# A change to a kernel

A Trainium2 kernel in raw Bass. Each change is traced through the code before it is run; then its result is given, and at the end why.

## The inputs

The reference program's inputs, by name, type and shape:

~~~text
x: float32 [1354, 256]
adj: float32 [1354, 1354]
L0_gnn_Wq: float32 [256, 256]
L0_gnn_bq: float32 [256]
L0_gnn_Wk: float32 [256, 256]
L0_gnn_bk: float32 [256]
L0_gnn_Wv: float32 [256, 256]
L0_gnn_bv: float32 [256]
L1_gnn_W_sa: float32 [256, 256]
L1_gnn_a_sa: float32 [1, 512]
L1_gnn_W_gcnb: float32 [256, 256]
L1_gnn_b_gcnb: float32 [256]
L1_gnn_Wa: float32 [1, 512]
L1_gnn_ba: float32 [1]
L1_gnn_Wb: float32 [1, 512]
L1_gnn_bb: float32 [1]
L2_gnn_W: float32 [256, 256]
L2_gnn_b: float32 [256]
L3_gnn_W: float32 [256, 256]
L3_gnn_U: float32 [256, 256]
~~~

## The kernel

This version passes the check below. Parts that the changes do not touch are left out, as marked.

~~~python
from contextlib import ExitStack
import concourse.bass as bass
from concourse import mybir
ALU = mybir.AluOpType
ACT = mybir.ActivationFunctionType
AX_X = mybir.AxisListType.X
F32 = mybir.dt.float32
F32R = mybir.dt.float32r
BF16 = mybir.dt.bfloat16
P = 128
N = 1354
D = 256
C = D // P
NB = -(-N // P)
# ... lines 15 to 17 left out
BANK = 512
PER = BANK // P
NG = -(-NB // PER)
NT = NG * NB
# ... lines 22 to 27 stand in the diff
TINY = 2.0 ** -60
HALF_SCALE = 0.5 * D ** -0.5
def rows(b):
    return LAST if b == NB - 1 else P
# ... lines 32 to 35 left out
class Banks:
    def __init__(self, scores, shifts, moved, values, sums):
# ... lines 38 to 44 stand in the diff
ITEMS = ([("g", b) for b in range(8)] + [("h", b) for b in range(4)] + [("left", 0)] + [("h", b) for b in range(4, 8)]
         + [("left", 1)] + [("g", b) for b in range(8, NB)] + [("h", b) for b in range(8, NB)] + [("left", 2)])
def graph_layers_kernel(nc, x, adjT, wq, wk, wvT, wsa, wgcn, w2, w3, w3T, u3T, asa, cols, rws, eye, out):
    with ExitStack() as ctx:
        def sb(name, shape, dt=F32, home=ctx):
            return home.enter_context(nc.sbuf_tensor(name, shape, dt))
        def sem(name):
            return ctx.enter_context(nc.semaphore(name))
        def sems(name, n):
            return [sem(f"{name}{k}") for k in range(n)]
        def f(ap):
            return ap.bitcast(F32)
        x_sb = sb("x_sb", [P, NB, D])
# ... lines 58 to 64 stand in the diff
            v3 = sb("v3", [P, NB, D], F32, late)
            w_ring = sb("w_ring", [P, RING, BANK], F32, late)
            total = sb("total", [P, 2, BANK], F32, late)
# ... lines 68 to 77 stand in the diff
        gram = sb("gram", [P, C, D])
        rows_sb = sb("rows_sb", [P, 3 * D + 2])
# ... lines 80 to 97 left out
        ez = sb("ez", [P, NB, 2])
        ral = sb("ral", [P, NB, 2])
# ... lines 100 to 106 stand in the diff
        g = [t[:, :].rearrange("p (b w) -> p b w", w=W) for t in (big_hi, big_lo)]
        tT = [t[:, 0:C * N].rearrange("p (c n) -> p c n", c=C) for t in (mid_hi, mid_lo)]
        hb = [t[:, :].rearrange("p (b c n) -> p b c n", c=C, n=P) for t in (mid_hi, mid_lo)]
        at = [t[:, 0:RING * BANK].rearrange("p (r n) -> p r n", r=RING) for t in (mid_hi, mid_lo)]
        def staged(k):
            return s_sb[:, k, :].rearrange("p (c n) -> p c n", c=C)
        w3T_sb, u3T_sb, uw, wq_sb, wk_sb = (staged(k) for k in (8, 9, 10, 11, 12))
        bq_rep = s_sb[:, 14, 0:C * P].rearrange("p (c n) -> p c n", c=C)
        left = s_sb[:, 0:3, :]
        t2 = s_sb[:, 3:7, :].rearrange("p (u h) (b d) -> p u (h b) d", u=2, d=D)
        vb = m_sb[:, :, :].rearrange("p u (h d) -> p (u h) d", d=D)
        bv_row, b2_row, bg_row, bab = rows_sb[:, 0:D], rows_sb[:, D:2 * D], rows_sb[:, 2 * D:3 * D], rows_sb[:, 3 * D:]
# ... lines 119 to 124 stand in the diff
            return t[0:rows(n % NB), n % RING, 0:CW[n // NB]]
        def adj_tile(n):
            gi, j = n // NB, n % NB
            return adjT_sb[0:rows(j), j, gi * BANK:gi * BANK + CW[gi]]
# ... lines 129 to 134 left out
        ps = ctx.enter_context(nc.psum_tensor("ps", [P, 8, BANK], F32))
# ... lines 136 to 139 left out
        cols_in, ident_in, w_in, wv_in, lw_in, row_in = (sem(n) for n in ("cols_in", "ident_in", "w_in", "wv_in", "lw_in",
                                                                          "row_in"))
        wsa_in, wg_in, w2_in, w3_in, asa_in = (sem(n) for n in ("wsa_in", "wg_in", "w2_in", "w3_in", "asa_in"))
        x_in, a_in = sems("x_in", NG), sems("a_in", 6)
        out_sent, pads_set, consts_set, prep_v = sem("out_sent"), sem("pads_set"), sem("consts_set"), sem("prep_v")
        gq_mm, rcol_mm, bcol_mm, uw_mm, gram_mm = (sem(n) for n in ("gq_mm", "rcol_mm", "bcol_mm", "uw_mm", "gram_mm"))
        rcol_set, bqk_set, uw_set, gram_set, wlr_set, wext_set = (
            sem(n) for n in ("rcol_set", "bqk_set", "uw_set", "gram_set", "wlr_set", "wext_set"))
        whi, wlo = sems("whi", 7), sems("wlo", 7)
        st, mv, veps, rstd, ln = (sem(n) for n in ("st", "mv", "veps", "rstd", "ln"))
        zd, zt, hhi, hlo = (sem(n) for n in ("zd", "zt", "hhi", "hlo"))
        x_add = sems("x_add", 4)
        t_mm, t_hi, t_lo = sems("t_mm", 2), sems("t_hi", 2), sems("t_lo", 2)
        v_mm, vhi, vlo = sems("v_mm", 2), sems("vhi", 2), sem("vlo")
# ... lines 154 to 163 stand in the diff
        ahi, alo, alo_odd, xb_mm, xa_mm = sem("ahi"), sem("alo"), sem("alo_odd"), sem("xb_mm"), sem("xa_mm")
        summed, masked, leaky_done, e_hi, e_f, e_lo = (
            sem(n) for n in ("summed", "masked", "leaky_done", "e_hi", "e_f", "e_lo"))
        zz_set, zz_max, t2_set, ez_set, al_set, ral_set, t2_scaled = (
            sem(n) for n in ("zz_set", "zz_max", "t2_set", "ez_set", "al_set", "ral_set", "t2_scaled"))
        rs_set, rsi_set, sal_set, joined, th_set = (sem(n) for n in ("rs_set", "rsi_set", "sal_set", "joined", "th_set"))
        p2_mm, biased, h2hi, h2lo, mask2, agg2 = (sem(n) for n in ("p2_mm", "biased", "h2hi", "h2lo", "mask2", "agg2"))
        eye_add, w_set, tot_add, tot_mm = sem("eye_add"), sem("w_set"), sem("tot_add"), sem("tot_mm")
        def wait(eng, s, value):
            if value > 0:
                eng.wait_ge(s, value)
# ... lines 175 to 180 left out
        def _(sp):
            def weight(dst, src, signal):
                sp.dma_start(dst, src.rearrange("(c p) n -> p c n", p=P)).then_inc(signal, 16)
# ... lines 184 to 186 left out
            def adj_part(gi, j0, j1, signal):
                at_ = slice(gi * BANK, gi * BANK + CW[gi])
                sp.dma_start(adjT_sb[:, j0:j1, at_], adjT[:, j0:j1, at_]).then_inc(signal, 16)
            sp.dma_start(cols_sb[:, :, :], cols).then_inc(cols_in, 16)
            x_part(0, 4, x_in[0])
# ... lines 192 to 212 stand in the diff
            sp.wait_ge(wlo[2], 1)
            weight(raw_a[:, :, 0:D], w2, w2_in)
            sp.wait_ge(wlo[3], 1)
            weight(raw_b[:, :, 0:D], w3, w3_in)
# ... lines 217 to 221 left out
        def _(pool):
# ... lines 223 to 226 left out
            def norm(layer, gi):
                b0, b1 = blocks(gi)[0], last_of(gi)
                pool.wait_ge(mv, NB * layer + b1)
                pool.tensor_scalar(mr_all[:, b0:b1, 1], mr_all[:, b0:b1, 1], EPS, None, ALU.add)
                pool.tensor_scalar(mr_all[:, b0:b1, 0], mr_all[:, b0:b1, 0], -1.0, None, ALU.mult).then_inc(veps, 1)
                pool.wait_ge(veps, NG * layer + gi + 1)
                pool.tensor_tensor(mr_all[:, b0:b1, 1], mr_all[:, b0:b1, 1], mhalf[:, 0:1].broadcast_to((P, b1 - b0)),
                                   ALU.pow).then_inc(rstd, 1)
# ... lines 235 to 245 stand in the diff
                                   ALU.add).then_inc(bv_add, 1)
            for gi in range(NG):
                norm(0, gi)
# ... lines 249 to 260 stand in the diff
                pool.tensor_scalar(right[:, b0:b1], sx[:, b0:b1, 0], TINY, None, ALU.mult).then_inc(right_set, 1)
                pool.tensor_tensor(ext[:, b0:b1, :], sx[:, b0:b1, 2:4], bab.unsqueeze(1).broadcast_to((P, b1 - b0, 2)),
                                   ALU.add).then_inc(right_set, 1)
            def adj_lo(n):
                pool.wait_ge(ahi, n + 1)
                wait(pool, xb_mm, n - 2)
                pool.tensor_tensor(ring(at[1], n), adj_tile(n), f(ring(at[0], n)), ALU.subtract).then_inc(alo_odd, 1)
            def plus_half(b):
                pool.wait_ge(zd, NB + b + 1)
                pool.tensor_scalar(x_sb[0:rows(b), b, :], x_sb[0:rows(b), b, :], 0.5, None, ALU.add).then_inc(half_add, 1)
# ... lines 271 to 293 left out
            def plus_eye(b):
                r, n = rows(b), (b // PER) * NB + b
                pool.wait_ge(mask2, n + 1)
                pool.tensor_tensor(adjT_sb[0:r, b, b * P:b * P + r], adjT_sb[0:r, b, b * P:b * P + r], ident[0:r, 0:r],
                                   ALU.add).then_inc(eye_add, 1)
# ... lines 299 to 305 left out
            norm(3, 0)
            for b in range(4, 8):
                plus_eye(b)
            norm(3, 1)
# ... lines 310 to 317 stand in the diff
                act.activation(dst, src, ACT.Copy, scale=scale).then_inc(whi[k], 1)
            def z(b, layer):
                act.wait_ge(ln, NG * layer + b // PER + 1)
                wait(act, zt, NB * layer + b - 3)
                act.activation(z_buf[:, b % 4, :], x_sb[:, b, :], ACT.Identity, bias=mr_all[:, b, 0:1],
                               scale=mr_all[:, b, 1:2]).then_inc(zd, 1)
            def h_hi(b, layer):
                act.wait_ge(zt, NB * layer + b + 1)
                if layer == 1 and b == 0:
                    act.wait_ge(s_mm[0], NT)
                if layer == 2 and b == 0:
                    act.wait_ge(xb_mm, NT)
                act.activation(h_block(b, layer)[0], turned(b, layer)[:, :, 0:rows(b)], ACT.Relu).then_inc(hhi, 1)
            def t_hi_part(gi, a):
                for m, bank in enumerate((B3 if a else B0).moved):
                    dst = tT[0][:, m, gi * BANK:gi * BANK + CW[gi]]
                    act.wait_ge(t_mm[a], 2 * gi + m + 1)
                    if a:
                        act.activation(dst, ps[:, bank, 0:CW[gi]], ACT.Copy, scale=TINY).then_inc(t_hi[a], 1)
                    else:
                        act.activation(dst, ps[:, bank, 0:CW[gi]], ACT.Identity, bias=bqk[:, m:m + 1]).then_inc(t_hi[a], 1)
            def values(b, a):
                bank = (B3 if a else B0).values[b % 2]
                act.wait_ge(v_mm[a], b + 1)
                dst = v3[0:rows(b), b, :] if a else v_hi[0:rows(b), b, 0:D]
                act.activation(dst, ps[0:rows(b), bank, 0:D], ACT.Copy).then_inc(vhi[a], 1)
            def exps(n):
                act.wait_ge(s_sub[0], n + 1)
# ... lines 346 to 402 stand in the diff
                    values(s + 2, 0)
                if s + 7 < NB:
                    z(s + 7, 0)
                if s == 6:
# ... lines 407 to 420 stand in the diff
                    act.wait_ge(t_mm[0], 2 * NG)
# ... lines 422 to 575 left out
            for s in range(NB):
# ... lines 577 to 589 left out
                if s == 10:
                    values(9, 1)
                    values(10, 1)
            def exp3(n):
                gi, j = n // NB, n % NB
# ... lines 595 to 605 stand in the diff
            def split_lo(k, dst, src, hi, scale=None):
                dve.wait_ge(whi[k], 1)
                if scale is None:
                    dve.tensor_tensor(dst, src, f(hi), ALU.subtract).then_inc(wlo[k], 1)
                else:
                    dve.scalar_tensor_tensor(out=dst, in0=src, scalar=scale, in1=f(hi), op0=ALU.mult,
                                             op1=ALU.subtract).then_inc(wlo[k], 1)
# ... lines 613 to 620 left out
            def h_lo(b, layer):
                hi, lo = h_block(b, layer)
                dve.wait_ge(hhi, NB * layer + b + 1)
                dve.scalar_tensor_tensor(out=lo, in0=turned(b, layer)[:, :, 0:rows(b)], scalar=0.0, in1=f(hi), op0=ALU.max,
                                         op1=ALU.subtract).then_inc(hlo, 1)
            def t_lo_part(gi, a):
                for m, bank in enumerate((B3 if a else B0).moved):
                    at_ = slice(gi * BANK, gi * BANK + CW[gi])
                    dve.wait_ge(t_hi[a], 2 * gi + m + 1)
                    if a:
                        dve.scalar_tensor_tensor(out=tT[1][:, m, at_], in0=ps[:, bank, 0:CW[gi]], scalar=TINY,
                                                 in1=f(tT[0][:, m, at_]), op0=ALU.mult, op1=ALU.subtract).then_inc(
                                                     t_lo[a], 1)
                    else:
                        dve.scalar_tensor_tensor(out=tT[1][:, m, at_], in0=ps[:, bank, 0:CW[gi]], scalar=bqk[:, m:m + 1],
                                                 in1=f(tT[0][:, m, at_]), op0=ALU.add, op1=ALU.subtract).then_inc(
                                                     t_lo[a], 1)
            def values_lo(b):
                r, bank = rows(b), B0.values[b % 2]
                dve.wait_ge(vhi[0], b + 1)
                dve.tensor_scalar(r_all[0:r, b:b + 1], ps[0:r, bank, D:D + 1], bqc[0:r, 0:1], None, ALU.add)
                dve.tensor_tensor(v_lo[0:r, b, 0:D], ps[0:r, bank, 0:D], f(v_hi[0:r, b, 0:D]), ALU.subtract).then_inc(vlo, 1)
            def add(n):
                gi, j = n // NB, n % NB
                dve.wait_ge(a_in[(0 if j < 3 else 1 if j < 6 else 2 if j < 9 else 3) if gi == 0 else 3 + gi], 16)
                dve.wait_ge(s_mm[0], n + 1)
                wait(dve, plo, n - SLOTS + 1)
                if n == 8:
                    dve.wait_ge(gram_mm, 1)
                if n == 11:
                    dve.wait_ge(bcol_mm, 1)
                dve.tensor_tensor(slot(n), ps[0:rows(j), B0.scores[n % 2], 0:CW[gi]], adj_tile(n),
                                  ALU.add).then_inc(s_add[0], 1)
            def top(gi, a, op):
# ... lines 655 to 660 left out
                if a == 0:
                    r = r_all[:, gi * PER:gi * PER + k]
                    dve.wait_ge(mx_red[0], gi + 1)
                    dve.tensor_tensor(mxr[:, gi % 2, 0:k], mxr[:, gi % 2, 0:k], r, ALU.add).then_inc(mx_sum, 1)
                    dve.wait_ge(mx_sum, gi + 1)
                    dve.tensor_tensor(mx[:, gi % 2, 0:k], mxr[:, gi % 2, 0:k], r, ALU.subtract).then_inc(mx_set[0], 1)
            def running(n, a, op):
                gi, j = n // NB, n % NB
# ... lines 669 to 693 stand in the diff
                for b in blocks(gi):
                    r, bank = rows(b), B0.sums[b % PER]
                    dve.reciprocal(rinv[0:r, b:b + 1], ps[0:r, bank, D:D + 1]).then_inc(rinv_set[0], 1)
                for b in blocks(gi):
                    r, bank = rows(b), B0.sums[b % PER]
                    dve.wait_ge(rinv_set[0], b + 1)
# ... lines 700 to 721 stand in the diff
            dve.wait_ge(cols_in, 16)
# ... lines 723 to 726 left out
            def first_stats(gi):
                dve.wait_ge(x_in[gi], 32 if gi == NG - 1 else 16)
                for b in blocks(gi):
                    stats(b, 0)
                for b in blocks(gi):
                    aggr(b, 0)
            first_stats(0)
# ... lines 734 to 770 stand in the diff
                        dve.tensor_tensor_reduce(z_junk, raw_a[:, c, 0:D], asa_sb[:, 1 - s, :], 1.0, 0.0, ALU.mult, ALU.add,
# ... lines 772 to 798 stand in the diff
                    split_lo(3, wb_lo[:, :, :], raw_b[:, :, :], wb_hi[:, :, :])
# ... lines 800 to 804 left out
                if 38 <= s < 42:
                    h_lo(s - 38, 1)
# ... lines 807 to 815 stand in the diff
                wait(dve, xb_mm, n - 2)
                dve.tensor_tensor(ring(at[1], n), adj_tile(n), f(ring(at[0], n)), ALU.subtract).then_inc(alo, 1)
            def mask(n):
                dve.wait_ge(summed, n + 1)
                dve.scalar_tensor_tensor(out=sum1(n), in0=adj_tile(n), scalar=0.0, in1=sum1(n), op0=ALU.is_equal,
                                         op1=ALU.add).then_inc(masked, 1)
# ... lines 822 to 825 left out
            def e_lo_part(n):
                dve.wait_ge(e_f, n + 1)
                wait(dve, xa_mm, n - 2)
# ... lines 829 to 991 left out
            def add3(n):
                gi, j = n // NB, n % NB
                dve.wait_ge(s_mm[1], n + 1)
# ... lines 995 to 1016 stand in the diff
                for b in blocks(gi):
                    r, bank = rows(b), B3.shifts[gi % 2]
                    dve.reciprocal(rinv[0:r, b:b + 1], ps[0:r, bank, b % PER:b % PER + 1]).then_inc(rinv_set[1], 1)
                for b in blocks(gi):
                    r, bank = rows(b), B3.sums[b % PER]
                    dve.wait_ge(rinv_set[1], b + 1)
                    dve.scalar_tensor_tensor(out=x_sb[0:r, b, :], in0=ps[0:r, bank, 0:D], scalar=rinv[0:r, b:b + 1],
                                             in1=x_sb[0:r, b, :], op0=ALU.mult, op1=ALU.add).then_inc(x_add[3], 1)
# ... lines 1025 to 1041 left out
            for s in range(NB, NT + LAG - 1):
                for gi in range(NG):
                    if s == NB * gi + 12:
                        top(gi, 1, ALU.min)
                    if gi < 2 and s == NB * gi + 26:
# ... lines 1047 to 1055 stand in the diff
        def _(pe):
            def turn(b, layer):
                pe.wait_ge(zd, NB * layer + b + 1)
                wait(pe, hlo, NB * layer + turned_before(b, layer) if turned_before(b, layer) else 0)
# ... lines 1060 to 1062 left out
            def weight_product(bank, lhsT, rhs):
                for m in range(C):
                    for c in range(C):
                        ins = pe.matmul(ps[:, bank, m * D:(m + 1) * D], lhsT[:, c, m * P:(m + 1) * P], rhs[:, c, :],
                                        start=(c == 0), stop=(c == C - 1))
                return ins
# ... lines 1069 to 1080 left out
            def values(b, a):
                layer = 3 if a else 0
                bank = (B3 if a else B0).values[b % 2]
                pe.wait_ge(hlo, NB * layer + b + 1)
                if a:
                    wait(pe, vhi[1], b - 1)
                else:
                    wait(pe, vlo, b - 1)
                n = D if a else W
                project(ps[0:rows(b), bank, 0:n], b, layer, (wb_hi, wb_lo), n).then_inc(v_mm[a], 1)
            def make_t(gi, a):
                layer = 3 if a else 0
                pe.wait_ge(hlo, NB * layer + last_of(gi))
                for m, bank in enumerate((B3 if a else B0).moved):
                    wait(pe, t_lo[a], 2 * (gi - 1) + m + 1)
                    at_ = slice(gi * BANK, gi * BANK + CW[gi])
                    for c in range(C):
                        ins = products(pe, ps[:, bank, 0:CW[gi]],
                                       (wa_hi[:, c, m * P:(m + 1) * P], wa_lo[:, c, m * P:(m + 1) * P]),
                                       (hT[0][:, c, at_], hT[1][:, c, at_]), c == 0, c == C - 1)
                    ins.then_inc(t_mm[a], 1)
            def score(n, a):
                gi, j = n // NB, n % NB
                banks, layer = (B3, 3) if a else (B0, 0)
                pe.wait_ge(t_lo[a], 2 * gi + 2)
                pe.wait_ge(hlo, NB * layer + (max(j + 1, 8) if a else j + 1))
                wait(pe, s_add[a], n - 1)
                at_, mine = slice(gi * BANK, gi * BANK + CW[gi]), slice(j * P, j * P + rows(j))
                for c in range(C):
                    ins = products(pe, ps[0:rows(j), banks.scores[n % 2], 0:CW[gi]],
                                   (hT[0][:, c, mine], hT[1][:, c, mine]), (tT[0][:, c, at_], tT[1][:, c, at_]),
                                   c == 0, c == C - 1)
                ins.then_inc(s_mm[a], 1)
            def turn_max(gi, a):
# ... lines 1115 to 1121 stand in the diff
                    k = b % PER
                    ins = pe.transpose(ps[:, bank, k * P:(k + 1) * P], m_sb[:, gi % 2, k * P:(k + 1) * P], ident[:, :])
                ins.then_inc(mt_mm[a], 1)
            def spread_max(gi, a):
# ... lines 1126 to 1131 left out
                ins.then_inc(mb_mm[a], 1)
            def weighted(n, banks, left_, right_, cols_, before_lo):
                gi, j = n // NB, n % NB
                k = rows(j)
                for b in blocks(gi):
                    mine = slice((b % PER) * P, (b % PER) * P + rows(b))
# ... lines 1138 to 1141 left out
                for b in blocks(gi):
                    mine = slice((b % PER) * P, (b % PER) * P + rows(b))
# ... lines 1144 to 1146 left out
            def aggregate0(n):
                gi = n // NB
                pe.wait_ge(phi, n + 1)
                if n == 0:
                    pe.wait_ge(hlo, NB)
                    pe.wait_ge(vlo, NB)
                    pe.wait_ge(t_lo[0], 2 * NG)
# ... lines 1154 to 1159 stand in the diff
            weight_column(6, wq_sb, bk_col).then_inc(rcol_mm, 1)
            pe.wait_ge(ident_in, 16)
# ... lines 1162 to 1166 left out
                ins = pe.matmul(ps[:, 5, C:C + 1], bq_rep[:, c, :], bk_col[:, c:c + 1],
                                start=(c == 0), stop=(c == C - 1))
# ... lines 1169 to 1206 stand in the diff
                        pe.wait_ge(h1lo, b_ + 1)
# ... lines 1208 to 1214 stand in the diff
                bank = item("g", b)
# ... lines 1216 to 1228 left out
            for s in range(NB, NT + LAG):
# ... lines 1230 to 1233 left out
                for gi in range(NG):
                    if s == NB * gi + 11:
                        turn_max(gi, 0)
# ... lines 1237 to 1243 stand in the diff
                if 38 <= s < 42:
# ... lines 1245 to 1262 left out
            def aggregate_a(n):
# ... lines 1264 to 1272 left out
                weighted(n, XA_BANKS, (p_hi, p_lo), (v_hi, v_lo), W, lambda: pe.wait_ge(e_lo, n + 1)).then_inc(xa_mm, 1)
# ... lines 1274 to 1284 left out
            lay_left(1)
# ... lines 1286 to 1291 stand in the diff
            turn(10, 1)
# ... lines 1293 to 1326 left out
            def aggregate2(n):
# ... lines 1328 to 1339 left out
                for b in blocks(gi):
                    mine = slice((b % PER) * P, (b % PER) * P + rows(b))
# ... lines 1342 to 1373 left out
            def aggregate3(n):
                gi, j = n // NB, n % NB
                k = rows(j)
                pe.wait_ge(w_set, n + 1)
# ... lines 1378 to 1380 left out
                if n % NB == 0:
                    wait(pe, x_add[3], last_of(gi - 1) if gi else 0)
                for b in blocks(gi):
                    mine = slice((b % PER) * P, (b % PER) * P + rows(b))
                    ins = pe.matmul(ps[0:rows(b), B3.sums[b % PER], 0:D], w_ring[0:k, n % RING, mine], v3[0:k, j, :],
                                    start=(j == 0), stop=(j == NB - 1))
# ... lines 1387 to 1393 stand in the diff
                                    total[:, gi % 2, k * P:k * P + rows(b)], ones[:, :], start=True, stop=True)
                ins.then_inc(tot_mm, 1)
            for s in range(NT + LAG):
# ... lines 1397 to 1455 left out
~~~

## The check

Each version is built for the chip and then run in the instruction-level simulator with its race detector on. The run must end, and the outputs must be finite and agree with the reference within bounds. A version can fail by a data race, a semaphore race, a deadlock, NaN or inf, wrong values, a read of memory that it has not written, or a refusal by the build. The simulator fills memory that was never written with NaN and refuses most reads of bytes that still belong to an earlier tile.

## Change 1, to the kernel above

~~~diff
--- before.py
+++ after.py
@@ -22,6 +22,7 @@
 CW = [min(BANK, N - g * BANK) for g in range(NG)]
 LAG = 15
 SLOTS = 15
+SLOTS3 = 18
 RING = 3
 LEAD = 8
 EPS = 1e-5
@@ -38,7 +39,7 @@
         self.scores, self.shifts, self.moved, self.values, self.sums = scores, shifts, moved, values, sums
 B0 = Banks([0, 1], [2, 3], [3, 7], [6, 5], [4, 5, 6, 7])
 B3 = Banks([4, 5], [6, 7], [6, 7], [1, 2], [0, 1, 2, 3])
-TURNED = [[2, 4] * 5 + [2], [3, 7] * 4 + [3, 3, 3], [7, 3] * 4 + [7, 6, 7], [3, 4] * 4 + [3, 0, 3]]
+TURNED = [[2, 4] * 5 + [2], [3, 7] * 4 + [3, 2, 3], [7, 3] * 4 + [7, 6, 7], [3, 4] * 4 + [3, 0, 3]]
 XB_BANKS, XA_BANKS = [4, 5, 6, 7], [0, 1, 2, 3]
 P2_BANKS = [4, 5]
 G2_BANKS = [[0, 1, 2, 3], [4, 5, 6, 7], [0, 1, 2]]
@@ -58,7 +59,9 @@
         adjT_sb = sb("adjT_sb", [P, NB, N])
         big_hi, big_lo = sb("big_hi", [P, NB * W], F32R), sb("big_lo", [P, NB * W], F32R)
         mid_hi, mid_lo = sb("mid_hi", [P, NB * C * P], F32R), sb("mid_lo", [P, NB * C * P], F32R)
-        p_hi, p_lo = sb("p_hi", [P, RING, BANK], F32R), sb("p_lo", [P, RING, BANK], F32R)
+        with ExitStack() as early:
+            p_hi, p_lo = sb("p_hi", [P, RING, BANK], F32R, early), sb("p_lo", [P, RING, BANK], F32R, early)
+        more = sb("more", [P, 2 * RING, BANK])
         with ExitStack() as early:
             v_hi, v_lo = sb("v_hi", [P, NB, W], F32R, early), sb("v_lo", [P, NB, W], F32R, early)
         with ExitStack() as late:
@@ -68,10 +71,9 @@
         sb("v_home", [P, 2 * NB * W])
         with ExitStack() as early:
             asa_sb = sb("asa_sb", [P, 2, D], F32, early)
-        nz = sb("nz", [P, 2, BANK], BF16)
+        nz = sb("nz", [P, N + 2], BF16)
         s_sb = sb("s_sb", [P, SLOTS, BANK])
         m_sb = sb("m_sb", [P, 2, BANK])
-        mb_sb = sb("mb_sb", [P, BANK])
         wa_hi, wa_lo = sb("wa_hi", [P, C, WA], F32R), sb("wa_lo", [P, C, WA], F32R)
         wb_hi, wb_lo = sb("wb_hi", [P, C, W], F32R), sb("wb_lo", [P, C, W], F32R)
         raw_a, raw_b = sb("raw_a", [P, C, WA]), sb("raw_b", [P, C, W])
@@ -100,7 +102,6 @@
         rs1 = sb("rs1", [P, NB])
         rsi = sb("rsi", [P, NB])
         sal = sb("sal", [P, NB])
-        degp = sb("degp", [P, NB, NG])
         deg = sb("deg", [P, NB])
         rdeg = sb("rdeg", [P, NB])
         hT = [t[:, 0:C * N].rearrange("p (c n) -> p c n", c=C) for t in (big_hi, big_lo)]
@@ -119,6 +120,9 @@
         bq_col, bk_col = cols_sb[:, 0, :], cols_sb[:, 1, :]
         def slot(n):
             return s_sb[0:rows(n % NB), n % SLOTS, 0:CW[n // NB]]
+        def slot3(n):
+            k = n % SLOTS3
+            return (s_sb[:, k, :] if k < SLOTS else more[:, k - SLOTS, :])[0:rows(n % NB), 0:CW[n // NB]]
         def sum1(n):
             return s_sb[0:rows(n % NB), 9 + n % 6, 0:CW[n // NB]]
         def ring(t, n):
@@ -154,10 +158,10 @@
         s_mm, s_add, s_max, s_sub = sems("s_mm", 2), sems("s_add", 2), sems("s_max", 2), sems("s_sub", 2)
         mt_mm, mx_red, mx_sum, mx_set, mb_mm = (sems("mt_mm", 2), sems("mx_red", 2), sem("mx_sum"), sems("mx_set", 2),
                                                 sems("mb_mm", 2))
-        mb_set = sems("mb_set", 2)
         phi, pf, plo, agg = sem("phi"), sems("pf", 2), sem("plo"), sems("agg", 2)
         bv_add, rinv_set = sem("bv_add"), sems("rinv_set", 2)
-        nz_set, nz_sum, deg_sum, rdeg_set = sem("nz_set"), sem("nz_sum"), sem("deg_sum"), sem("rdeg_set")
+        idle_set = sem("idle_set")
+        nz_set, nz_sum, rdeg_set = sem("nz_set"), sem("nz_sum"), sem("rdeg_set")
         g_mm, ghi, glo, h_mm, h1hi, h1lo, sx_set = (
             sem(n) for n in ("g_mm", "ghi", "glo", "h_mm", "h1hi", "h1lo", "sx_set"))
         left_mm, left_set, right_set, half_add = sem("left_mm"), sem("left_set"), sem("right_set"), sem("half_add")
@@ -192,21 +196,21 @@
             weight(wq_sb, wq, w_in)
             weight(wk_sb, wk, w_in)
             sp.dma_start(ident[:, :], eye).then_inc(ident_in, 16)
+            weight(w3T_sb, w3T, lw_in)
+            weight(u3T_sb, u3T, lw_in)
             x_part(4, 8, x_in[1])
             weight(raw_b[:, :, 0:D], wvT, wv_in)
             x_part(8, NB - 1, x_in[2])
             sp.wait_ge(pads_set, 1)
             sp.dma_start(x_sb[0:LAST, NB - 1, :], x[(NB - 1) * P:N, :]).then_inc(x_in[2], 16)
             adj_part(0, 0, 3, a_in[0])
-            weight(w3T_sb, w3T, lw_in)
-            weight(u3T_sb, u3T, lw_in)
             adj_part(0, 3, 6, a_in[1])
             adj_part(0, 6, 9, a_in[2])
             adj_part(0, 9, NB, a_in[3])
             sp.dma_start(rows_sb[:, :], rws.partition_broadcast(P)).then_inc(row_in, 16)
-            adj_part(1, 0, NB, a_in[4])
             weight(raw_a[:, :, 0:D], wsa, wsa_in)
             sp.dma_start(asa_sb[:, :, :], asa.partition_broadcast(P)).then_inc(asa_in, 16)
+            adj_part(1, 0, NB, a_in[4])
             adj_part(2, 0, NB, a_in[5])
             sp.wait_ge(wlo[1], 1)
             weight(raw_b[:, :, 0:D], wgcn, wg_in)
@@ -235,11 +239,6 @@
                 pool.wait_ge(rstd, NG * layer + gi + 1)
                 pool.tensor_tensor(mr_all[:, b0:b1, 0], mr_all[:, b0:b1, 0], mr_all[:, b0:b1, 1],
                                    ALU.mult).then_inc(ln, 1)
-            def shift(n, a):
-                gi, j = n // NB, n % NB
-                pool.wait_ge(mb_set[a], gi + 1)
-                pool.wait_ge(s_max[a], 10 * (gi + 1))
-                pool.tensor_tensor(slot(n), slot(n), mb_sb[0:rows(j), 0:CW[gi]], ALU.subtract).then_inc(s_sub[a], 1)
             def add_bv(b):
                 pool.wait_ge(zd, b + 1)
                 pool.tensor_tensor(x_sb[0:rows(b), b, :], x_sb[0:rows(b), b, :], bv_row[0:rows(b), :],
@@ -249,12 +248,8 @@
             pool.wait_ge(row_in, 16)
             for b in range(NB):
                 add_bv(b)
-            for n in range(NT):
-                shift(n, 0)
-                if n == 19:
-                    norm(1, 0)
-                if n == 30:
-                    norm(1, 1)
+            norm(1, 0)
+            norm(1, 1)
             def sides(gi):
                 b0, b1 = blocks(gi)[0], last_of(gi)
                 pool.wait_ge(sx_set, b1)
@@ -310,8 +305,15 @@
             for b in range(8, NB):
                 plus_eye(b)
             norm(3, 2)
+            def add_total(n):
+                gi, j = n // NB, n % NB
+                pool.wait_ge(w_set, n + 1)
+                if j:
+                    wait(pool, tot_add, 10 * gi + j - 1)
+                    r = total[0:rows(j), gi % 2, 0:CW[gi]]
+                    pool.tensor_tensor(r, r, slot3(n), ALU.add).then_inc(tot_add, 1)
             for n in range(NT):
-                shift(n, 1)
+                add_total(n)
         @block.scalar
         def _(act):
             def split(k, dst, src, scale=1.0):
@@ -346,57 +348,49 @@
                 wait(act, agg[0], n - 2)
                 act.activation(ring(p_hi, n), slot(n), ACT.Exp, scale=2.0).then_inc(phi, 1)
                 act.activation(slot(n), slot(n), ACT.Exp, scale=2.0).then_inc(pf[0], 1)
-            def copy_max(gi, a):
-                bank = (B3 if a else B0).shifts[gi % 2]
-                act.wait_ge(mb_mm[a], gi + 1)
-                wait(act, s_sub[a], NB * gi)
-                act.activation(mb_sb[:, 0:CW[gi]], ps[:, bank, 0:CW[gi]], ACT.Copy).then_inc(mb_set[a], 1)
             def degree(k):
-                u = nz[0:rows(k % NB), k % 2, 0:CW[k // NB]]
+                u = nz[0:rows(k), 0:N]
                 act.wait_ge(nz_set, k + 1)
-                act.activation(u, u, ACT.Copy, accum_out=degp[0:rows(k % NB), k % NB, k // NB:k // NB + 1]).then_inc(
-                    nz_sum, 1)
+                act.activation(u, u, ACT.Copy, accum_out=deg[0:rows(k), k:k + 1]).then_inc(nz_sum, 1)
             def g_hi(b):
                 act.wait_ge(g_mm, b + 1)
-                bank = ITEMS.index(("g", b)) % 3
+                bank = ITEMS.index(("g", b)) % 2
                 act.activation(g[0][0:rows(b), b, :], ps[0:rows(b), bank, 0:W], ACT.Copy).then_inc(ghi, 1)
             def h1_hi(b):
                 act.wait_ge(h_mm, b + 1)
-                bank = ITEMS.index(("h", b)) % 3
+                bank = ITEMS.index(("h", b)) % 2
                 act.activation(sx[0:rows(b), b, :], ps[0:rows(b), bank, D:WA], ACT.Copy).then_inc(sx_set, 1)
                 act.activation(v_hi[0:rows(b), b, 0:D], ps[0:rows(b), bank, 0:D], ACT.Copy).then_inc(h1hi, 1)
             def lay_left(gi):
                 act.wait_ge(left_mm, gi + 1)
-                bank = ITEMS.index(("left", gi)) % 3
+                bank = ITEMS.index(("left", gi)) % 2
                 act.activation(left[:, gi, 0:CW[gi]], ps[:, bank, 0:CW[gi]], ACT.Copy, scale=TINY).then_inc(left_set, 1)
             z(0, 0)
             z(1, 0)
-            h_hi(0, 0)
-            z(2, 0)
-            h_hi(1, 0)
-            z(3, 0)
             act.wait_ge(gq_mm, 1)
             split(0, wa_hi[:, :, 0:D], ps[:, 3, :].rearrange("p (c n) -> p c n", c=C), HALF_SCALE)
+            z(2, 0)
+            h_hi(0, 0)
+            z(3, 0)
+            h_hi(1, 0)
             h_hi(2, 0)
             h_hi(3, 0)
+            act.wait_ge(uw_mm, 1)
+            act.activation(uw, ps[:, 1, :].rearrange("p (c n) -> p c n", c=C), ACT.Copy).then_inc(uw_set, 1)
+            z(4, 0)
             act.wait_ge(wv_in, 16)
             act.wait_ge(rcol_set, 1)
             split(1, wb_hi[:, :, :], raw_b[:, :, :])
-            z(4, 0)
-            z(5, 0)
-            h_hi(4, 0)
-            values(0, 0)
             act.wait_ge(bqk_set, 1)
             t_hi_part(0, 0)
+            act.wait_ge(gram_mm, 1)
+            act.activation(gram[:, :, :], ps[:, 0, :].rearrange("p (c n) -> p c n", c=C), ACT.Copy).then_inc(gram_set, 1)
+            h_hi(4, 0)
+            z(5, 0)
+            values(0, 0)
             values(1, 0)
-            act.wait_ge(uw_mm, 1)
-            act.activation(uw, ps[:, 7, :].rearrange("p (c n) -> p c n", c=C), ACT.Copy).then_inc(uw_set, 1)
             z(6, 0)
             for s in range(NB):
-                if s == 2:
-                    act.wait_ge(gram_mm, 1)
-                    act.activation(gram[:, :, :], ps[:, 1, :].rearrange("p (c n) -> p c n", c=C),
-                                   ACT.Copy).then_inc(gram_set, 1)
                 if 1 <= s and s + 4 < NB:
                     h_hi(s + 4, 0)
                 if s + 2 < NB:
@@ -407,14 +401,13 @@
                     t_hi_part(1, 0)
                 if s == 9:
                     t_hi_part(2, 0)
+                if 6 <= s:
+                    degree(s - 6)
             for s in range(NB, NT + 13):
-                if s - NB < NT:
-                    degree(s - NB)
-                for gi in range(NG):
-                    if s == NB * gi + 13:
-                        copy_max(gi, 0)
                 if s >= 13:
                     exps(s - 13)
+                if 6 <= s < NB + 6:
+                    degree(s - 6)
                 if s == 14:
                     act.wait_ge(wext_set, 1)
                     act.wait_ge(wsa_in, 16)
@@ -595,11 +588,9 @@
                 act.wait_ge(s_sub[1], n + 1)
                 if j == 0:
                     wait(act, tot_mm, gi - 1)
-                    act.activation(total[0:rows(j), gi % 2, 0:CW[gi]], slot(n), ACT.Exp, scale=-1.0 / TINY)
-                act.activation(slot(n), slot(n), ACT.Exp, scale=-1.0 / TINY).then_inc(pf[1], 1)
+                    act.activation(total[0:rows(j), gi % 2, 0:CW[gi]], slot3(n), ACT.Exp, scale=-1.0 / TINY)
+                act.activation(slot3(n), slot3(n), ACT.Exp, scale=-1.0 / TINY).then_inc(pf[1], 1)
             for n in range(NT):
-                if n % NB == 0:
-                    copy_max(n // NB, 1)
                 exp3(n)
         @block.vector
         def _(dve):
@@ -669,25 +660,30 @@
                 if j == 0:
                     return
                 dve.wait_ge(s_add[a], n + 1)
-                m = m_sb[0:rows(j), gi % 2, 0:CW[gi]]
+                m, mine = m_sb[0:rows(j), gi % 2, 0:CW[gi]], slot3 if a else slot
                 if j == 1:
                     wait(dve, mt_mm[a], gi - 1)
-                    dve.tensor_tensor(m, slot(n - 1), slot(n), op).then_inc(s_max[a], 1)
+                    dve.tensor_tensor(m, mine(n - 1), mine(n), op).then_inc(s_max[a], 1)
                 else:
                     dve.wait_ge(s_max[a], 10 * gi + j - 1)
-                    dve.tensor_tensor(m, m, slot(n), op).then_inc(s_max[a], 1)
+                    dve.tensor_tensor(m, m, mine(n), op).then_inc(s_max[a], 1)
+            def shift(n, a):
+                gi, j = n // NB, n % NB
+                bank, mine = (B3 if a else B0).shifts[gi % 2], slot3 if a else slot
+                dve.wait_ge(mb_mm[a], gi + 1)
+                dve.wait_ge(s_max[a], 10 * (gi + 1))
+                dve.tensor_tensor(mine(n), mine(n), ps[0:rows(j), bank, 0:CW[gi]], ALU.subtract).then_inc(s_sub[a], 1)
             def weights_lo(n):
                 dve.wait_ge(pf[0], n + 1)
                 wait(dve, agg[0], n - 2)
                 dve.tensor_tensor(ring(p_lo, n), slot(n), f(ring(p_hi, n)), ALU.subtract).then_inc(plo, 1)
             def nonzero(k):
-                wait(dve, nz_sum, k - 1)
+                wait(dve, nz_sum, k)
                 if k == 0:
                     dve.wait_ge(wext_set, 1)
-                if k in (0, 11, 22):
-                    dve.wait_ge(a_in[3 if k == 0 else 3 + k // NB], 16)
-                dve.tensor_scalar(nz[0:rows(k % NB), k % 2, 0:CW[k // NB]], adj_tile(k), 0.0, None,
-                                  ALU.not_equal).then_inc(nz_set, 1)
+                    for part in a_in:
+                        dve.wait_ge(part, 16)
+                dve.tensor_scalar(nz[0:rows(k), 0:N], adjT_sb[0:rows(k), k, :], 0.0, None, ALU.not_equal).then_inc(nz_set, 1)
             def add_out(gi):
                 dve.wait_ge(agg[0], NB * (gi + 1))
                 dve.wait_ge(bv_add, NB)
@@ -700,22 +696,22 @@
                     dve.scalar_tensor_tensor(out=x_sb[0:r, b, :], in0=ps[0:r, bank, 0:D], scalar=rinv[0:r, b:b + 1],
                                              in1=x_sb[0:r, b, :], op0=ALU.mult, op1=ALU.add).then_inc(x_add[0], 1)
             def g_lo(b):
-                r, bank = rows(b), ITEMS.index(("g", b)) % 3
+                r, bank = rows(b), ITEMS.index(("g", b)) % 2
                 dve.wait_ge(ghi, b + 1)
                 dve.tensor_tensor(g[1][0:r, b, :], ps[0:r, bank, 0:W], f(g[0][0:r, b, :]), ALU.subtract).then_inc(glo, 1)
             def h1_lo(b):
-                r, bank = rows(b), ITEMS.index(("h", b)) % 3
+                r, bank = rows(b), ITEMS.index(("h", b)) % 2
                 dve.wait_ge(h1hi, b + 1)
                 dve.tensor_tensor(v_lo[0:r, b, 0:D], ps[0:r, bank, 0:D], f(v_hi[0:r, b, 0:D]),
                                   ALU.subtract).then_inc(h1lo, 1)
+            dve.memset(m_sb[:, :, :], 0.0).then_inc(idle_set, 1)
             dve.memset(f(v_hi[:, :, D:D + 1]), 1.0)
             dve.memset(f(v_hi[:, :, D + 1:W]), 0.0)
             dve.memset(f(v_lo[:, :, D:W]), 0.0)
             dve.memset(raw_b[:, :, D + 1:W], 0.0)
             dve.memset(ones[:, :], 1.0)
-            dve.memset(degp[:, :, :], 1.0)
+            dve.memset(deg[:, :], 1.0)
             dve.memset(r_all[:, :], 0.0)
-            dve.memset(m_sb[:, 0, CW[2]:BANK], 0.0)
             dve.memset(sx[:, :, :], 0.0)
             dve.memset(zz[:, :, :], 0.0)
             dve.memset(rs1[:, :], 1.0)
@@ -734,37 +730,28 @@
             first_stats(1)
             dve.wait_ge(gq_mm, 1)
             split_lo(0, wa_lo[:, :, 0:D], ps[:, 3, :].rearrange("p (c n) -> p c n", c=C), wa_hi[:, :, 0:D], HALF_SCALE)
-            h_lo(0, 0)
             dve.wait_ge(rcol_mm, 1)
             dve.tensor_scalar(raw_b[:, :, D:D + 1], ps[:, 6, 0:C].unsqueeze(2), HALF_SCALE, None,
                               ALU.mult).then_inc(rcol_set, 1)
-            h_lo(1, 0)
-            first_stats(2)
+            h_lo(0, 0)
             dve.wait_ge(bcol_mm, 1)
             dve.tensor_scalar(bqk[:, :], ps[:, 5, 0:C], HALF_SCALE, None, ALU.mult)
             dve.tensor_scalar(bqc[:, :], ps[:, 5, C:C + 1], HALF_SCALE, None, ALU.mult).then_inc(bqk_set, 1)
+            h_lo(1, 0)
             h_lo(2, 0)
             h_lo(3, 0)
+            first_stats(2)
             split_lo(1, wb_lo[:, :, :], raw_b[:, :, :], wb_hi[:, :, :])
             dve.wait_ge(bqk_set, 1)
+            t_lo_part(0, 0)
             h_lo(4, 0)
             values_lo(0)
-            t_lo_part(0, 0)
             values_lo(1)
-            for s in range(NB):
-                if 1 <= s and s + 4 < NB:
-                    h_lo(s + 4, 0)
-                add(s)
-                running(s, 0, ALU.max)
-                if s + 2 < NB:
-                    values_lo(s + 2)
-                if s == 6:
-                    t_lo_part(1, 0)
-                if s == 9:
-                    t_lo_part(2, 0)
+            z_junk = s_sb[:, 14, 0:D]
             def weights1():
                 dve.wait_ge(asa_in, 16)
                 dve.wait_ge(wsa_in, 16)
+                dve.wait_ge(bcol_mm, 1)
                 for c in range(C):
                     for s in range(2):
                         wait(dve, wlr_set, 2 * c + s)
@@ -772,27 +759,43 @@
                                                  wlr[:, c, s:s + 1]).then_inc(wlr_set, 1)
                 dve.wait_ge(wlr_set, 4)
                 dve.tensor_copy(raw_a[:, :, D:D + 2], wlr[:, :, :]).then_inc(wext_set, 1)
-            z_junk = s_sb[:, 14, 0:D]
+            for s in range(NB):
+                if 1 <= s and s + 4 < NB:
+                    h_lo(s + 4, 0)
+                add(s)
+                running(s, 0, ALU.max)
+                if s == 4:
+                    weights1()
+                if s >= 5:
+                    nonzero(s - 5)
+                if s + 2 < NB:
+                    values_lo(s + 2)
+                if s == 6:
+                    t_lo_part(1, 0)
+                if s == 9:
+                    t_lo_part(2, 0)
             def weights1_b():
                 dve.wait_ge(wlo[1], 1)
                 dve.tensor_copy(raw_b[:, :, D:D + 1], cols_sb[:, 2, :].unsqueeze(2))
                 dve.tensor_copy(raw_b[:, :, D + 1:W], cols_sb[:, 4, :].unsqueeze(2)).then_inc(wext_set, 1)
             for s in range(NB, NT + LAG - 1):
                 if s == NB:
-                    weights1()
                     weights1_b()
                 for gi in range(NG):
                     if s == NB * gi + 12:
                         top(gi, 0, ALU.max)
                     if gi < 2 and s == NB * gi + 26:
                         add_out(gi)
+                if s < NT:
+                    add(s)
+                if 13 <= s < NT + 13:
+                    shift(s - 13, 0)
+                if s < NT:
+                    running(s, 0, ALU.max)
                 if s >= 14:
                     weights_lo(s - 14)
-                if s < NT:
-                    add(s)
-                    running(s, 0, ALU.max)
-                if s - NB < NT:
-                    nonzero(s - NB)
+                if s < 16:
+                    nonzero(s - 5)
                 if s == 16:
                     split_lo(2, wa_lo[:, :, :], raw_a[:, :, :], wa_hi[:, :, :])
                 if s == 19:
@@ -807,9 +810,7 @@
                 if 39 <= s < 43:
                     g_lo(s - 39)
                 if s == 45:
-                    dve.wait_ge(nz_sum, NT)
-                    dve.tensor_reduce(deg[:, :], degp[:, :, :], AX_X, ALU.add).then_inc(deg_sum, 1)
-                    dve.wait_ge(deg_sum, 1)
+                    dve.wait_ge(nz_sum, NB)
                     dve.reciprocal(rdeg[:, :], deg[:, :]).then_inc(rdeg_set, 1)
             def adj_lo(n):
                 dve.wait_ge(ahi, n + 1)
@@ -995,22 +996,17 @@
                 for b in range(NB):
                     if (b // PER) * NB + b == n:
                         dve.wait_ge(eye_add, b + 1)
-                wait(dve, w_set, n - SLOTS + 1)
-                dve.scalar_tensor_tensor(out=slot(n), in0=adj_tile(n), scalar=0.0,
+                if n >= SLOTS3:
+                    k = n - SLOTS3
+                    dve.wait_ge(w_set, k + 1)
+                    wait(dve, tot_add, 10 * (k // NB) + k % NB)
+                dve.scalar_tensor_tensor(out=slot3(n), in0=adj_tile(n), scalar=0.0,
                                          in1=ps[0:rows(j), B3.scores[n % 2], 0:CW[gi]], op0=ALU.is_le,
                                          op1=ALU.subtract).then_inc(s_add[1], 1)
-            def add_total(n):
-                gi, j = n // NB, n % NB
-                if j == 0:
-                    return
-                dve.wait_ge(pf[1], n + 1)
-                r = total[0:rows(j), gi % 2, 0:CW[gi]]
-                wait(dve, tot_add, 10 * gi + j - 1)
-                dve.tensor_tensor(r, r, slot(n), ALU.add).then_inc(tot_add, 1)
             def times_s(n):
                 dve.wait_ge(pf[1], n + 1)
                 wait(dve, agg[1], n - 2)
-                dve.tensor_tensor(ring(w_ring, n), slot(n), adj_tile(n), ALU.mult).then_inc(w_set, 1)
+                dve.tensor_tensor(ring(w_ring, n), slot3(n), adj_tile(n), ALU.mult).then_inc(w_set, 1)
             def out3(gi):
                 dve.wait_ge(tot_mm, gi + 1)
                 dve.wait_ge(agg[1], NB * (gi + 1))
@@ -1047,9 +1043,11 @@
                         out3(gi)
                 if s < NT:
                     add3(s)
+                if 13 <= s < NT + 13:
+                    shift(s - 13, 1)
+                if s < NT:
                     running(s, 1, ALU.min)
                 if s >= 14:
-                    add_total(s - 14)
                     times_s(s - 14)
             out3(2)
         @block.tensor
@@ -1115,7 +1113,7 @@
                 bank = (B3 if a else B0).shifts[gi % 2]
                 pe.wait_ge(s_max[a], 10 * (gi + 1))
                 if gi == 2:
-                    pe.wait_ge(mb_set[a], 1)
+                    pe.wait_ge(s_sub[a], NB)
                     if a:
                         pe.wait_ge(rinv_set[1], PER)
                 for b in blocks(gi):
@@ -1154,6 +1152,9 @@
                 if n % NB == 0:
                     wait(pe, x_add[0], last_of(gi - 1) if gi else 0)
                 weighted(n, B0.sums, (p_hi, p_lo), (v_hi, v_lo), W, lambda: pe.wait_ge(plo, n + 1)).then_inc(agg[0], 1)
+            pe.wait_ge(idle_set, 1)
+            for k in range(14):
+                pe.matmul(ps[:, 0, 0:D], m_sb[:, 0, 0:P], m_sb[:, 1, 0:D], start=True, stop=True)
             pe.wait_ge(w_in, 32)
             weight_product(3, wq_sb, wk_sb).then_inc(gq_mm, 1)
             pe.wait_ge(cols_in, 16)
@@ -1169,38 +1170,34 @@
             ins.then_inc(bcol_mm, 1)
             turn(2, 0)
             turn(3, 0)
+            pe.wait_ge(lw_in, 32)
+            weight_product(1, u3T_sb, w3T_sb).then_inc(uw_mm, 1)
             pe.wait_ge(wlo[0], 1)
+            pe.wait_ge(bqk_set, 1)
+            make_t(0, 0)
+            pe.wait_ge(uw_set, 1)
+            weight_product(0, w3T_sb, uw).then_inc(gram_mm, 1)
             turn(4, 0)
             pe.wait_ge(wlo[1], 1)
-            pe.wait_ge(bqk_set, 1)
             values(0, 0)
-            make_t(0, 0)
             values(1, 0)
-            pe.wait_ge(lw_in, 32)
-            pe.wait_ge(t_lo[0], 2)
-            weight_product(7, u3T_sb, w3T_sb).then_inc(uw_mm, 1)
+            pe.wait_ge(gram_set, 1)
             for s in range(NB):
                 if 1 <= s and s + 4 < NB:
                     turn(s + 4, 0)
-                if s == 3:
-                    pe.wait_ge(gram_set, 1)
                 score(s, 0)
                 if s + 2 < NB:
                     values(s + 2, 0)
-                if s == 1:
-                    pe.wait_ge(uw_set, 1)
-                    pe.wait_ge(s_add[0], 2)
-                    weight_product(1, w3T_sb, uw).then_inc(gram_mm, 1)
                 if s == 6:
                     make_t(1, 0)
                 if s == 9:
                     make_t(2, 0)
             def item(kind, b):
                 k = ITEMS.index((kind, b))
-                if k < 3:
-                    pe.wait_ge(*((mb_set[0], NG) if k == 2 else (s_add[0], NT)))
+                if k < 2:
+                    pe.wait_ge(s_add[0], NT)
                 else:
-                    kind_, b_ = ITEMS[k - 3]
+                    kind_, b_ = ITEMS[k - 2]
                     if kind_ == "g":
                         pe.wait_ge(glo, b_ + 1)
                     elif kind_ == "h":
@@ -1208,7 +1205,7 @@
                         pe.wait_ge(sx_set, b_ + 1)
                     else:
                         pe.wait_ge(left_set, b_ + 1)
-                return k % 3
+                return k % 2
             def project_g(b):
                 pe.wait_ge(hlo, NB + b + 1)
                 pe.wait_ge(wlo[3], 1)
@@ -1237,7 +1234,7 @@
                     if s == NB * gi + 12:
                         spread_max(gi, 0)
                 if s == 36:
-                    pe.wait_ge(mb_set[0], 2)
+                    pe.wait_ge(s_sub[0], 2 * NB)
                     pe.wait_ge(x_add[0], 2 * PER)
                     turn(0, 1)
                     turn(1, 1)
@@ -1286,6 +1283,7 @@
             aggregate_b(0)
             aggregate_b(1)
             turn(8, 1)
+            pe.wait_ge(s_sub[0], NT)
             turn(9, 1)
             aggregate_b(2)
             project_g(8)
@@ -1387,7 +1385,7 @@
                 ins.then_inc(agg[1], 1)
             def add_up(gi):
                 pe.wait_ge(tot_add, 10 * (gi + 1))
-                pe.wait_ge(mb_set[1], gi + 1)
+                pe.wait_ge(s_sub[1], NB * (gi + 1))
                 for b in blocks(gi):
                     k = b % PER
                     ins = pe.matmul(ps[0:rows(b), B3.shifts[gi % 2], k:k + 1],
~~~

### Trace

1. Hunks in order.
- `SLOTS3 = 18`. `TURNED[1][9]` goes from bank 3 to bank 2.
- `p_hi`/`p_lo` go in a closed stack, and `more` [P,6,512] takes their place. `nz` becomes [P, N+2]. `mb_sb` and `degp` go. `slot3` is new.
- Semaphores `mb_set` and `deg_sum` go; `idle_set` comes.
- SP: w3T/u3T move earlier, and wsa/asa move ahead of `adj_part(1)`.
- `shift` moves from Pool to DVE and reads PSUM; Pool takes `add_total`.
- ACT: `copy_max` goes, `degree` works on whole rows, items use `% 2`, the opening is reordered, uw is in bank 1 and gram in bank 0.
- DVE: `nonzero` on rows, `weights1` at s==4, new loop order, `add3` waits.
- PE: 14 idle matmuls, a new opening, `s_sub` waits, two item banks.

2. Space. `p_hi` plus `p_lo` is 2·3·2048 = 12288 bytes and `more` is 6·2048 = 12288. `nz` grows from 2048 to 2712, while 2048 (`mb_sb`) and 132 (`degp`) leave. The total shrinks.

3. Idle matmuls. They read `m_sb` columns 0:128 and 0:256, written by the full `memset` that signals `idle_set`. The first overwrite of `m_sb` is `running(1,0)`. It waits on `s_add[0]`, which follows `s_mm[0]`, a later PE product, and matmuls complete in program order. For gi=2 (CW = 1354−1024 = 330) `m_sb[:,0]` columns 330 to 511 hold group 0 maxima, which are finite.

4. Opening, run for deadlock. PE issues gq, rcol, turns 0 and 1 with bcol, then turn(2) needing hlo 1. DVE reaches `h_lo(0)` after `split_lo(0)` and `rcol_mm`; ACT supplies `h_hi(0)` after z(2), which needs no turn. turn(3) needs hlo 2: `h_lo(1)` comes after `bcol_mm`, already issued. PE then issues uw (bank 1), and `make_t(0,0)` needs wlo[0], bqk_set and hlo 4, all given before DVE reaches `split_lo(1)`. ACT copies uw after `h_hi(3)`, then z(4), split 1, `t_hi_part(0)` and gram. PE turn(4) has zd 5 and hlo 3. The chain runs out.

5. Banks there. Bank 3 (gq) is released by `wlo[0]`, bank 6 (rcol) by `wlo[1]`, since `raw_b` was built from it, and bank 5 by `bqk_set`. Bank 0 (gram) and bank 1 (uw) are released by `pe.wait_ge(gram_set, 1)`; ACT copies uw before gram. Staging slots 8 to 10 are protected by `if n == 8: dve.wait_ge(gram_mm, 1)`.

6. `weights1` at s==4. `z_junk` is slot 14, where `bq_rep` lives. Does it overwrite an operand of bcol? The added `dve.wait_ge(bcol_mm, 1)` answers that. `nz` lies over `asa_sb`; `nonzero(0)` waits `wext_set` 1, signalled after the last `asa_sb` read. wsa, asa and all `adj_part` DMAs precede SP's `wlo[1]` wait, so waiting for all six `a_in` at s=5 can end.

7. Degree handshake, one buffer. At DVE s=5 `nonzero(0)` waits nz_sum 0. At s=6 `nonzero(1)` needs `degree(0)`, which ACT does at s=6 after `t_hi_part(1,0)`. PE's `make_t(1,0)` needs hlo 8 (s=3) and t_lo 1 and 2, already there. At s=9 `nonzero(4)` needs `degree(3)` behind `t_hi_part(2,0)`; its products need t_lo 3 and 4 from DVE s=6. At s=15 `nonzero(10)` needs `degree(9)`, behind `exps(2)`, which needs s_sub 3; `shift(2)` stands earlier in that DVE trip. DVE produces 0..5 in the first loop and 6..10 in the second; ACT gives 0..4, then 5..10. The final wait is nz_sum 11 = NB.

8. `shift` on DVE, a=0. Operands are one SBUF slot and one PSUM bank, legal for VectorE. `shift(0)` at s=13 needs mb_mm 1 (PE s=12) and s_max 10 (DVE s=10). The s_max wait also shows that the adds landed, because `running` waited on `s_add`. `shift(32)` falls at s=45; the loop ends at 46. `add(s)` needs plo s−14, that is `weights_lo(s-15)`, from the previous trip. No cycle.

9. Shift banks. Bank 2 serves gi 0 and 2. `turn_max(2)` at PE s=33 waits `s_sub` 11, reached at DVE s=23. Bank 3 is read until `shift(21)`, s=34, and `turn(0,1)` waits s_sub 22. The gi=2 reads of bank 2 run to s_sub 33: items use only banks 0 and 1 now, behind `s_add[0]` 33, and `turn(9,1)` into bank 2 follows `pe.wait_ge(s_sub[0], NT)`. turn(8) and turn(10) stay on bank 3.

10. Two item banks. All five printed uses and `item` changed to `% 2`, with the wait on `ITEMS[k - 2]`. The printed DVE trips do `h_lo` at 38 to 41 and `g_lo` at 39 to 42, so the reader of item k−2 runs ahead of the need. The later consumer order is left out; items 18 (g8) and 17 (left1) wait on h7 and h6. Nothing printed shows a cycle.

11. Layer 3 slots. `add3(18)` overwrites slot 0 after w_set 1 and no tot_add; n=19 needs w_set 2 and tot_add 1, exactly Pool's `add_total(1)`. n=29 has k=11: w_set 12, tot_add 10. n=32 has k=14: tot_add 13. Pool adds 10 per group, so 10·gi+j marks the read of item j. `times_s(k)` ran at s = k+14, four trips earlier. `more` is first written by `add3(15)`, behind `s_mm[1]` 16, which PE raises after its reads of `p_hi`/`p_lo`.

12. `total`. ACT writes it before the pf[1] increment of the same n; Pool's j=1 add waits w_set n+1, which DVE raised after pf[1] n+1. Consecutive adds wait on `tot_add`. `add_up` waits tot_add and `s_sub[1]` NB(gi+1), so its column writes follow the shift reads of banks 6 and 7. `turn_max(2,1)` waits s_sub 11 and rinv_set 4.

13. Removed waits: each printed `mb_set` wait has an `s_sub` successor, or, for item 2, loses bank 2 altogether. Pool's `norm(1,0)` and `norm(1,1)` no longer stand among the shifts.

14. No fault follows from the printed lines. The riskiest new access is the DVE read of bank 2 for gi=2 while PE begins layer 1; `pe.wait_ge(s_sub[0], NT)` before `turn(9,1)`, with items held to banks 0 and 1, closes it. The remaining doubt is the unprinted order of item consumers. The forecast is a pass.

Verdict before the run: it passes the check (chance of passing: 85 in 100).

### Result

The version passed the check. It also gave the right result on a Trainium2 chip.

## Why change 1 passed

A near version deadlocked:

~~~text
DeadlockException: Deadlock detected!
simulate(): machine quiescent with 33 timeline(s) still parked — deadlock:
  core 0 I-160: parked on SemWait { wait: SyncWait { sync_type: semaphore, id: 150, ant_name: Some("mv"), wait_mode: sem_ge_imm, wait_value: Some(19), wait_reg: None }, receive_overhead_ns: 35 }
  core 0 I-2082: parked on SemWait { wait: SyncWait { sync_type: semaphore, id: 156, ant_name: Some("hhi"), wait_mode: sem_ge_imm, wait_value: Some(15), wait_reg: None }, receive_overhead_ns: 7 }
[cut]
~~~

From that version to this one (the hunks that bear on the fault; 2 others are left out):

~~~diff
--- before.py
+++ after.py
@@ -40,5 +40,5 @@
 B0 = Banks([0, 1], [2, 3], [3, 7], [6, 5], [4, 5, 6, 7])
 B3 = Banks([4, 5], [6, 7], [6, 7], [1, 2], [0, 1, 2, 3])
-TURNED = [[2, 4] * 5 + [2], [3, 7] * 4 + [3, 3, 3], [7, 3] * 4 + [7, 6, 7], [3, 4] * 4 + [3, 0, 3]]
+TURNED = [[2, 4] * 5 + [2], [3, 7] * 4 + [3, 2, 3], [7, 3] * 4 + [7, 6, 7], [3, 4] * 4 + [3, 0, 3]]
 XB_BANKS, XA_BANKS = [4, 5, 6, 7], [0, 1, 2, 3]
 P2_BANKS = [4, 5]
@@ -1195,8 +1195,8 @@
             def item(kind, b):
                 k = ITEMS.index((kind, b))
-                if k < 3:
-                    pe.wait_ge(s_sub[0] if k == 2 else s_add[0], NT)
+                if k < 2:
+                    pe.wait_ge(s_add[0], NT)
                 else:
-                    kind_, b_ = ITEMS[k - 3]
+                    kind_, b_ = ITEMS[k - 2]
                     if kind_ == "g":
                         pe.wait_ge(glo, b_ + 1)
@@ -1206,5 +1206,5 @@
                     else:
                         pe.wait_ge(left_set, b_ + 1)
-                return k % 3
+                return k % 2
             def project_g(b):
                 pe.wait_ge(hlo, NB + b + 1)
@@ -1284,4 +1284,5 @@
             aggregate_b(1)
             turn(8, 1)
+            pe.wait_ge(s_sub[0], NT)
             turn(9, 1)
             aggregate_b(2)
~~~

The tight place is PSUM bank 2. `shift` on the vector queue reads it for group 2 until `shift(32, 0)`, in trip s = 45. `g_lo(0)` to `g_lo(3)` stand in trips 39 to 42 of that queue.

In the near version item 2, `("g", 2)`, sat in bank 2 and PE waited for `s_sub[0]` at `NT` = 33. The message shows a wait for `hhi` >= 15. That is 11 + 3 + 1, so `h_lo(3, 1)` in trip 41. By then at most `shift(28, 0)` has been issued, so `s_sub[0]` is at most 29. PE likely stood at item 2; the cut message does not show that. Even past `h_lo(3, 1)`, `g_lo(2)` in the same trip needs item 2's product, so the cycle is certain by the code. Pool's `mv` >= 19 is `norm(1, 1)`, a consequence.

Here item 2 takes bank 0 through `return k % 2`, and for that bank it waits only for `glo` 1, from trip 39. Bank 2 is next used by `turn(9, 1)`, behind `pe.wait_ge(s_sub[0], NT)`, placed after PE's loop, where `shift(32, 0)` no longer depends on it. The earlier kernel waited for `mb_set[0]` at 3: ACT's copy of the bank, which waited only for the shifts of groups 0 and 1 (`wait(act, s_sub[a], NB * gi)`, 22), not for those of group 2. The deciding rule comes from the code: in-order queues and semaphore counts.

The trace in hindsight. The forecast was right. Step 9 decided it: `items use only banks 0 and 1 now`, and `turn(9,1)` follows the wait for 33. Step 10 supplied the other half, with `g_lo` in trips 39 to 42, but never set those against `shift(32)` in trip 45, which is why the wait had to come late.

Step 13 is false in "each printed `mb_set` wait has an `s_sub` successor": Pool's `pool.wait_ge(mb_set[a], gi + 1)` became `dve.wait_ge(mb_mm[a], gi + 1)`.

Step 10 rested on left-out consumer order; the pass settles that no cycle arises there in the simulator.

To carry over. When a PSUM reader moves to a later place on another engine's queue, check each wait for its last read against what that queue must do first: a wait that closes the race can deadlock if earlier entries there need the waiting engine.
